# A change to a kernel

A Trainium2 kernel in raw Bass. Each change is traced through the code before it is run; then its result is given, and at the end why.

## The inputs

From the reference program:

~~~python
kernel_name = 'mk_adaln_d1_jaxref_r8_c0fe92'
~~~

The reference program's inputs, by name, type and shape:

~~~text
L0_attn_hidden_states: float32 [1, 2048, 512]
L0_attn_W_in: float32 [2048, 512]
L0_attn_conv_w: float32 [1024, 4]
L0_attn_conv_b: float32 [1024]
L0_attn_Wx: float32 [64, 1024]
L0_attn_dt_ln_w: float32 [32]
L0_attn_b_ln_w: float32 [16]
L0_attn_c_ln_w: float32 [16]
L0_attn_Wdt: float32 [1024, 32]
L0_attn_dt_bias: float32 [1024]
L0_attn_A: float32 [1024, 16]
L0_attn_D_param: float32 [1024]
L0_attn_W_out: float32 [512, 1024]
L0_ffn_W: float32 [512, 512]
L0_ffn_b: float32 [512]
L0_ffn_A: float32 [512, 32]
L0_ffn_Bmat: float32 [32, 512]
L0_ffn_LiMEs: float32 [8, 32]
L0_c: float32 [1, 512]
L0_wmod: float32 [512, 3072]
~~~

## The kernel

This version passes the check below. Parts that the changes do not touch are left out, as marked.

~~~python
import concourse.bass as bass
from concourse import mybir
from contextlib import ExitStack
L, H, D, NS, R, K = 2048, 512, 1024, 16, 32, 4
E, RANK = 8, 32
P = 128
T = 256
NC = L // T
TT = T // P
DB = D // P
KT = H // P
HB = DB // 2
PAIRS = DB // 2
ITEMS = 2 * NS
BANKS = 2 * ITEMS
USES = 8
# ... lines 17 to 19 left out
class Chunk:
    def __init__(self, k, turn, par):
        self.k, self.turn, self.par = k, turn, par
        self.links = {}
    def first(self):
        return isinstance(self.k, int) and self.k == 0
    def later(self, n):
        return not isinstance(self.k, int) or self.k >= n
def static(k):
    return Chunk(k, k // 2, k % 2)
def build(nc, x, w_in, conv_w, conv_b, w_x, dt_w, b_w, c_w, w_dt, dt_bias, a_neg, d_par, w_out,
# ... lines 31 to 35 left out
    with ExitStack() as ctx:
        def sb(name, *shape):
            return ctx.enter_context(nc.sbuf_tensor(name, list(shape), f32))
        def bank(name):
            return ctx.enter_context(nc.psum_tensor(name, [P, 512], f32))
        def sem(name):
            return ctx.enter_context(nc.semaphore(name))
        win = sb("win", P, KT, 2 * D)
        wx = sb("wx", P, DB, XP)
        wdt = sb("wdt", R, D)
        wout = sb("wout", P, DB, H)
        fw = sb("fw", P, KT, H)
        fw8 = sb("fw8", P, KT, E)
        fa = sb("fa", P, KT, RANK)
# ... lines 50 to 54 left out
        an = sb("an", P, NS, DB)
        cw = sb("cw", P, DB, K)
        cb = sb("cb", P, DB)
        dtb = sb("dtb", P, DB)
        dp = sb("dp", P, DB)
# ... lines 60 to 62 left out
        cnd = sb("cnd", P, KT)
        cnt = sb("cnt", P, 2, KT)
        mcol = sb("mcol", P, 4, KT)
        ident = sb("ident", P, P)
        ones = sb("ones", P, P)
        diag_d = sb("diag_d", P, DB, P)
        odd = sb("odd", P, 1)
        xt = [sb(f"xt{i}", P, TT, H) for i in range(2)]
        ht_in = [sb(f"ht_in{i}", P, KT, T) for i in range(2)]
        upre = sb("upre", P, DB, K - 1 + T)
        ub = sb("ub", P, DB, T)
        se = [sb(f"se{i}", P, 2, T) for i in range(2)]
        unused = sb("unused", P, 1)
# ... lines 76 to 87 left out
        delta = [sb(f"delta{i}", P, DB, T) for i in range(2)]
        du = [sb(f"du{i}", P, DB, T) for i in range(2)]
        brow = [sb(f"brow{i}", P, GROUP, T) for i in range(2)]
        drive = [sb(f"drive{i}", P, HB, T) for i in range(2)]
        st = [sb(f"st{i}", P, HB, T) for i in range(2)]
# ... lines 93 to 98 stand in the diff
        cbc = se[0][:].rearrange("p a t -> p (a t)").rearrange("p (k m) -> p k m", k=KT)
        gbc = xr
        bst = sb("bst", P, TT, 6)
        bmv = sb("bmv", P, TT, 2)
        brs = sb("brs", P, TT, 2)
# ... lines 104 to 120 left out
        bp = [bank(f"bp{i}") for i in range(2)]
        def nothing(c, p):
            pass
        def two(b):
            return (b if isinstance(b, bass.AP) else b[:, :]).rearrange("p (a t) -> p a t", a=2)
        w_loaded = [sem(f"w_loaded{i}") for i in range(4)]
# ... lines 127 to 136 left out
        setup_v = sem("setup_v")
        x_in = [sem(f"x_in{i}") for i in range(2)]
        f_full = [sem(f"f_full{i}") for i in range(2)]
        f_used = [sem(f"f_used{i}") for i in range(2)]
# ... lines 141 to 149 stand in the diff
        f_mrstd = sem("f_mrstd")
        f_bc = sem("f_bc")
        f_ln = sem("f_ln")
        f_du = sem("f_du")
# ... lines 154 to 159 left out
        scan_done = sem("scan_done")
        drive_ready = sem("drive_ready")
        carry_saved = sem("carry_saved")
        st_turned = sem("st_turned")
# ... lines 164 to 170 stand in the diff
        xr_in = sem("xr_in")
        r_var = sem("r_var")
        r_rstd = sem("r_rstd")
# ... lines 174 to 178 left out
        t_act = sem("t_act")
        t_pe = sem("t_pe")
        t_red = sem("t_red")
# ... lines 182 to 190 stand in the diff
            def __call__(self, c, ins, wait=True):
                n = c.links[self.s.name] = c.links.get(self.s.name, 0) + 1
                ins.then_inc(self.s, 1)
# ... lines 194 to 200 left out
        w_all = [16 * 10, 16, 16, 16 * 7]
        TAIL_W, TAIL_WT = 19, 5
        wt_all = [ub[0:E, 2 * q:2 * q + 2, :].rearrange("p a b -> p (a b)") for q in range(4)]
        block = ctx.enter_context(nc.Block())
        def over_chunks(eng, front, scan, back, gates):
            c0 = static(0)
            for p in range(ITEMS):
                front(c0, p)
            def chunk(c, prev, nxt):
                for p in range(ITEMS):
# ... lines 211 to 218 left out
            with eng.Fori(0, NC // 2 - 2) as m:
                c = [Chunk(2 * m + 1, m, 1), Chunk(2 * m + 2, m + 1, 0), Chunk(2 * m + 3, m + 1, 1),
                     Chunk(2 * m + 4, m + 2, 0)]
                chunk(c[1], c[0], c[2])
                chunk(c[2], c[1], c[3])
            chunk(static(NC - 2), static(NC - 3), static(NC - 1))
            last = static(NC - 1)
            chunk(last, static(NC - 2), None)
            return last
        @block.sync
        def _(sp):
            def load(dst, src, s):
                sp.dma_start(dst, src).then_inc(s, 16)
            def value(e):
                return e if isinstance(e, int) else sp.snap(e)
# ... lines 234 to 236 left out
            for j in (0, 1):
                load(spots[j][:].rearrange("p a b -> p (a b)").rearrange("p (k n) -> p k n", k=KT),
# ... lines 239 to 241 left out
            load(bw[:], b_w[None, :].broadcast_to([P, NS]), w_loaded[0])
            load(cwt[:], c_w[None, :].broadcast_to([P, NS]), w_loaded[0])
            for dst, src in ((dtw, dt_w), (an, a_neg), (cw, conv_w), (cb, conv_b), (dtb, dt_bias),
                             (dp, d_par), (wx, w_x), (wdt, w_dt)):
                load(dst[:], src, w_loaded[0])
            load(win[:, :, 0:D], w_in[:, :, 0:D], w_loaded[1])
            for j in (2, 3, 4, 5):
                load(spots[j][:].rearrange("p a b -> p (a b)").rearrange("p (k n) -> p k n", k=KT),
                     mods[j], mod_loaded)
            load(win[:, :, D:2 * D], w_in[:, :, D:2 * D], w_loaded[2])
            for dst, src in ((wout, w_out), (fw, ffn_w), (fa, ffn_a), (fb, ffn_b), (bm, bmat),
                             (lim, limes), (limt, limes_t)):
                load(dst[:], src, w_loaded[3])
# ... lines 255 to 268 stand in the diff
                if p == 0:
                    rows(c, 0)
                    rows(c, 1)
                elif p % (2 * GROUP) == 0 and p + 2 * GROUP < ITEMS:
                    rows(c, p // (2 * GROUP) + 1)
            def rows(c, g):
                if g == 0:
                    sp.wait_ge(b_out, 16 * c.k + 16)
                if g >= 2 or c.later(1):
                    sp.wait_ge(drive_ready, ITEMS * c.k + 2 * GROUP * (g - 1))
                load(brow[g % 2][:], b_dram[c.par, GROUP * g:GROUP * (g + 1), :][None].broadcast_to([P, GROUP, T]),
                     brow_in[g % 2])
            def back(c, p):
                if p == 0:
                    at = value(c.k * T)
                    if c.later(1):
                        sp.wait_ge(base_out, 16 * c.k)
# ... lines 286 to 293 stand in the diff
            last = over_chunks(sp, front, scan, back, nothing)
            for p in range(ITEMS):
                back(last, p)
            sp.wait_ge(base_out, 16 * NC)
            sp.wait_ge(y_added, BANKS * NC)
# ... lines 299 to 305 left out
        def _(pe):
            def mm(o, a, b, start=True, stop=True):
                return nc.tensor.matmul(o, a, b, start=start, stop=stop)
# ... lines 309 to 311 left out
            wm = [s[:].rearrange("p a b -> p (a b)").rearrange("p (k n) -> p k n", k=KT) for s in spots]
            for g, j in enumerate((0, 1, 3, 4)):
                for m in range(KT):
                    for q in range(KT):
                        last = mm(bp[0][:, g * KT + m:g * KT + m + 1], wm[j][:, q, m * P:(m + 1) * P],
                                  cnt[:, 1, q:q + 1], q == 0, q == KT - 1)
            last.then_inc(mod_full, 1)
            pe.wait_ge(cond_bc, 1)
            for g, j in enumerate((2, 5)):
                for q in range(KT):
                    last = mm(fp[g][:, :], cbc[:, q, :], wm[j][:, q, :], q == 0, q == KT - 1)
            last.then_inc(mod_full, 1)
            pe.wait_ge(mod_made, 3)
            pe.wait_ge(const_made, 3)
# ... lines 326 to 336 stand in the diff
                        for j in range(2):
                            for tt in range(TT):
                                last = nc.tensor.transpose(
# ... lines 340 to 348 stand in the diff
                            pe.wait_ge(w_loaded[1], 16)
                    if j == 0:
                        free(c, i % 2, 1 + i // 2)
                    for q in range(KT):
                        last = mm(two(fp[i % 2])[:, j, :], win[:, q, (2 * i + j) * P:(2 * i + j + 1) * P],
# ... lines 354 to 361 stand in the diff
                    for tt in range(TT):
                        free(c, tt, 3 + h)
                        for j in range(HB):
# ... lines 365 to 386 stand in the diff
                    free(c, b, 6 + i // 2)
                    for j in range(2):
                        last = mm(two(fp[b])[:, j, :], wdt[:, (2 * i + j) * P:(2 * i + j + 1) * P], dt_t[:])
                    last.then_inc(f_full[b], 1)
            def scan(c, p):
                item, h = ITEMS * c.k + p, p % 2
                pe.wait_ge(scan_done, 2 * item + 2)
                for tt in range(TT):
                    if p or c.later(1):
# ... lines 396 to 399 left out
                    last.then_inc(st_turned, 1)
            def back(c, p):
                if p < PAIRS:
# ... lines 403 to 447 stand in the diff
                        mm(bp[0][:, tt * E:(tt + 1) * E], ones[0:1, :], fb8[:], False, True)
# ... lines 449 to 470 stand in the diff
            pe.wait_ge(t_link, TAIL_W)
            pe.wait_ge(f_used[0], USES * NC)
            pe.wait_ge(f_used[1], USES * NC)
            banks = [fp[0], fp[1], decay[0], decay[1]]
            for q in range(4):
                for i in range(4):
# ... lines 477 to 484 stand in the diff
            for i in range(L // P):
                if i % 4 == 0:
                    pe.wait_ge(t_link, TAIL_W + i // 4 + 1)
                if i >= 4:
                    pe.wait_ge(out_ready, i - 3)
                mm(banks[i % 4][:, :], zall[:, i * P:(i + 1) * P], bm[:]).then_inc(t_pe, 1)
        @block.scalar
        def _(act):
            A = nc.scalar.activation
            nc.scalar.preload_act_table_set("natural_log_exp_and_others")
            act.wait_ge(mod_loaded, 16 * 7)
            A(cnt[:, 0, :], cnd[:], ACT.Exp, scale=-1.0).then_inc(cond_e, 1)
            act.wait_ge(mod_full, 2)
            for g in range(2):
                A(gbc[:, g, :], fp[g][:, :], ACT.Abs).then_inc(mod_abs, 1)
            act.wait_ge(w_loaded[0], w_all[0])
            act.wait_ge(mod_made, 2)
            flink = Links(act, f_alink, F_ALINKS)
            rlink = Links(act, r_alink, R_ALINKS)
# ... lines 504 to 517 stand in the diff
                            q = 2 * b + j
# ... lines 519 to 561 stand in the diff
                    if c.later(2):
                        act.wait_ge(decay_ready, BANKS * (k - 1))
                        act.wait_ge(drive_ready, ITEMS * (k - 1))
                    for j in range(2):
                        m = 2 * i + j
                        A(e[:, m, :], two(fp[b])[:, j, :], ACT.Abs, bias=dtb[:, m:m + 1])
                        last = A(dl[:, m, :], two(fp[b])[:, j, :], ACT.Relu, bias=dtb[:, m:m + 1])
                    last.then_inc(f_used[b], 1)
                    act.wait_ge(f_used[b], USES * k + 7 + i // 2)
                    s = slice(2 * i, 2 * i + 2)
                    flink(c, A(e[:, s, :], e[:, s, :], ACT.Exp, scale=-1.0))
                    A(e[:, s, :], e[:, s, :], ACT.Ln, bias=1.0).then_inc(f_ln, 1)
                if p == ITEMS - 1:
                    flink.close(c)
            def scan(c, p):
                n, h = divmod(p, 2)
                if n == 0:
                    act.wait_ge(f_du, PAIRS * c.k + 2 * h + 2)
                for b in range(2):
                    if p or c.later(1):
                        act.wait_ge(scan_done, BANKS * c.k + 2 * p + b - 1)
                    for j in range(2):
                        m = HB * h + 2 * b + j
                        last = A(two(decay[b])[:, j, :], delta[c.par][:, m, :], ACT.Exp,
                                 scale=an[:, n, m:m + 1])
# ... lines 587 to 627 stand in the diff
            for p in range(ITEMS):
                back(last_c, p)
            act.wait_ge(r_used[0], USES * NC)
            act.wait_ge(r_used[1], USES * NC)
            A(tw[0][:], hs[:], ACT.Abs, scale=odd[:]).then_inc(t_act, 1)
            A(tw[1][:], ds[:], ACT.Abs, scale=odd[:]).then_inc(t_act, 1)
            act.wait_ge(t_link, 8)
            A(tw[2][:], tw[2][:], ACT.Exp).then_inc(t_act, 1)
            act.wait_ge(t_link, 13)
            A(tw[3][:], tw[3][:], ACT.Exp, scale=-2.0).then_inc(t_act, 1)
            act.wait_ge(t_act, 4)
            A(tw[3][:], tw[3][:], ACT.Identity, bias=1.0).then_inc(t_act, 1)
            banks = [fp[0], fp[1], decay[0], decay[1]]
            for q in range(4):
                act.wait_ge(t_pe, q + 1)
                A(wt_all[q], banks[q][0:E, :], ACT.Copy).then_inc(t_act, 1)
        @block.gpsimd
        def _(gp):
# ... lines 646 to 651 left out
            G.memset(upre[:, :, 0:K - 1], 0.0)
            G.memset(carry[:], 0.0).then_inc(const_made, 1)
            gp.wait_ge(const_made, 3)
            gp.wait_ge(w_loaded[0], w_all[0])
            for i in range(DB):
                G.tensor_scalar(diag_d[:, i, :], ident[:], dp[:, i:i + 1], 1.0, ALU.mult, ALU.mult)
            G.tensor_scalar(wdt[:], wdt[:], dtw[:], 1.0, ALU.mult, ALU.mult).then_inc(folded, 1)
            glink = Links(gp, f_glink, F_GLINKS)
            def fold():
                gp.wait_ge(w_loaded[3], w_all[3])
# ... lines 662 to 664 left out
                gp.wait_ge(folded, 2)
                G.tensor_tensor(wout[:], wout[:], gbc[:, 0:1, :].broadcast_to([P, DB, H]), ALU.mult)
                G.tensor_tensor(fw[:], fw[:], gbc[:, 1:2, :].broadcast_to([P, KT, H]), ALU.mult)
# ... lines 668 to 675 stand in the diff
                    G.tensor_tensor(du[c.par][:, s, :], delta[c.par][:, s, :], ub[:, s, :],
                                    ALU.mult).then_inc(f_du, 1)
                if p == ITEMS - 1:
                    glink.close(c)
            def scan(c, p):
                n, h = divmod(p, 2)
                item = ITEMS * c.k + p
# ... lines 683 to 685 left out
                if n == 0:
                    gp.wait_ge(f_du, PAIRS * c.k + 2 * h + 2)
                if n or c.later(1):
                    gp.wait_ge(scan_done, 2 * item - 2)
                G.tensor_tensor(drive[h][:], du[c.par][:, HB * h:HB * (h + 1), :],
                                brow[(n // GROUP) % 2][:, n % GROUP:n % GROUP + 1, :].broadcast_to([P, HB, T]),
                                ALU.mult).then_inc(drive_ready, 1)
                if n or c.later(1):
                    m = n - 1 if n else NS - 1
                    G.tensor_copy(carry[:, m, HB * h:HB * (h + 1)], st[h][:, :, T - 1]).then_inc(carry_saved, 1)
                if c.first() and p == 4:
# ... lines 697 to 701 left out
        def _(dve):
            V = nc.vector
            steps = [0]
            def link0(ins):
                steps[0] += 1
                ins.then_inc(setup_v, 1)
# ... lines 708 to 711 left out
            link0(V.tensor_scalar(cnt[:, 0, :], cnt[:, 0, :], 1.0, None, ALU.add))
            link0(V.reciprocal(cnt[:, 0, :], cnt[:, 0, :]))
            V.tensor_tensor(cnt[:, 1, :], cnt[:, 0, :], cnd[:], ALU.mult).then_inc(cond_u, 1)
            dve.wait_ge(cond_u, 1)
            for q in range(KT):
                last = V.tensor_scalar(cbc[:, q, :], ones[:], cnt[:, 1, q:q + 1], None, ALU.mult)
            last.then_inc(cond_bc, 1)
            dve.wait_ge(mod_full, 2)
            mv = bp[0][:, 0:4 * KT].rearrange("p (g m) -> p g m", g=4)
            V.tensor_copy(mcol[:], mv).then_inc(mod_made, 1)
            dve.wait_ge(mod_made, 1)
            for g in (1, 3):
                last = V.tensor_scalar(mcol[:, g, :], mcol[:, g, :], 1.0, None, ALU.add)
            last.then_inc(mod_made, 1)
            dve.wait_ge(mod_abs, 2)
            for g in range(2):
                V.tensor_scalar(gbc[:, g, :], gbc[:, g, :], 0.25, None, ALU.max)
                link0(V.tensor_scalar(y[:, 2 * g:2 * g + 2, :], two(fp[g]), 0.0, 2.0, ALU.is_ge, ALU.mult))
                last = V.scalar_tensor_tensor(two(gbc[:, g, :]), y[:, 2 * g:2 * g + 2, :], -1.0, two(gbc[:, g, :]), ALU.add, ALU.mult)
            last.then_inc(mod_made, 1)
            flink = Links(dve, f_vlink, F_VLINKS)
            rlink = Links(dve, r_vlink, R_VLINKS)
            def front(c, p):
                k = c.k
                if p == 0:
                    dve.wait_ge(x_in[c.par], 16 * c.turn + 16)
                    for tt in range(TT):
                        flink(c, V.bn_stats(fst[:, tt, :], xt[c.par][:, tt, :]), tt == TT - 1)
                    V.memset(unused[:], 0.0)
# ... lines 741 to 783 stand in the diff
                    flink(c, V.tensor_tensor(ssq[:], ssm[:], ssm[:], ALU.mult))
                    V.reduce_sum(ms[:, :, 0], ssq[:, :, 0:R], AX)
# ... lines 786 to 792 stand in the diff
                    if c.later(2):
                        dve.wait_ge(y_added, BANKS * (k - 1))
                    for tt in range(TT):
                        V.tensor_scalar(dtn[:, tt, :], ssm[:, tt, 0:R], mr[:, tt, 0:1], None, ALU.mult)
                        V.scalar_tensor_tensor(bn[:, tt, :], ssm[:, tt, R:R + NS], mr[:, tt, 1:2], bw[:],
                                               ALU.mult, ALU.mult)
                        last = V.scalar_tensor_tensor(cn[c.par][:, tt, :], ssm[:, tt, R + NS:], mr[:, tt, 2:3],
                                                      cwt[:], ALU.mult, ALU.mult)
                    last.then_inc(f_bc, 1)
                    flink.close(c)
            def add_states(k, par, n, h):
                item = ITEMS * k + 2 * n + h
                for tt in range(TT):
# ... lines 806 to 808 left out
                    else:
                        dve.wait_ge(f_used[tt], USES * k + 4 + h)
                        dve.wait_ge(f_bc, k + 1)
                    o = acc[par][:, tt, h * 512:(h + 1) * 512]
                    V.scalar_tensor_tensor(o, stt[tt][:, :], cn[par][:, tt, n:n + 1], o, ALU.mult,
                                           ALU.add).then_inc(y_added, 1)
            def scan(c, p):
                n, h = divmod(p, 2)
                item = ITEMS * c.k + p
                dve.wait_ge(drive_ready, item + 1)
                if n or c.later(1):
                    dve.wait_ge(st_turned, 2 * item - 2)
                    dve.wait_ge(carry_saved, item - 1)
                elif h == 0:
                    dve.wait_ge(const_made, 3)
                for b in range(2):
                    dve.wait_ge(decay_ready, 2 * item + b + 1)
                    for j in range(2):
                        m = 2 * b + j
                        last = V.tensor_tensor_scan(st[h][:, m, :], two(decay[b])[:, j, :], drive[h][:, m, :],
                                                    carry[:, n, HB * h + m:HB * h + m + 1], ALU.mult, ALU.add)
                    last.then_inc(scan_done, 1)
                if p:
                    add_states(c.k, c.par, *divmod(p - 1, 2))
                elif c.later(1):
                    add_states(c.k - 1, 1 - c.par, NS - 1, 1)
            def back(c, p):
# ... lines 836 to 876 stand in the diff
                back(last_c, p)
            t = [0]
            def tl(ins):
                t[0] += 1
                ins.then_inc(t_link, 1)
# ... lines 882 to 888 left out
            tl(V.tensor_scalar(tmr[:], tmr[:], 1e-6, 2.0, ALU.max, ALU.mult))
            tl(V.reciprocal(tmr[:], tmr[:]))
            tl(V.tensor_scalar(tw[2][:], ds[:], tmr[:, 1:2], None, ALU.mult))
            tl(V.scalar_tensor_tensor(tw[2][:], hs[:], tmr[:, 0:1], tw[2][:], ALU.mult, ALU.add))
# ... lines 893 to 897 left out
            tl(V.tensor_tensor(tw[2][:], tw[2][:], each(tm[:, 1, :]), ALU.mult))
# ... lines 899 to 904 left out
            tl(V.tensor_tensor(tw[2][:], tw[2][:], tw[3][:], ALU.mult))
            tl(V.reduce_sum(tm[:, 2, :], tw[2][:], AX))
            tl(V.tensor_scalar(tm[:, 2, :], tm[:, 2, :], 1e-9, None, ALU.add))
            tl(V.reciprocal(tm[:, 2, :], tm[:, 2, :]))
            tl(V.tensor_tensor(tw[0][:], tw[2][:], each(tm[:, 2, :]), ALU.mult))
            assert t[0] == TAIL_W, t[0]
            pbanks = [bp[0], bp[1], stt[0], stt[1]]
            for q in range(4):
# ... lines 913 to 915 left out
                V.scalar_tensor_tensor(z, z, 0.5, pm, ALU.mult, ALU.mult).then_inc(t_link, 1)
            dve.wait_ge(base_in, 16 * len(base_tiles))
            banks = [fp[0], fp[1], decay[0], decay[1]]
            for i in range(lt):
                dve.wait_ge(t_pe, 8 + i + 1)
                o = base_tiles[i // 4][:, i % 4, :]
                V.tensor_tensor(o, banks[i % 4][:, :], o, ALU.add).then_inc(out_ready, 1)
INS = ["x", "w_in", "conv_w", "conv_b", "w_x", "dt_w", "b_w", "c_w", "w_dt", "dt_bias", "a_neg", "d_par", "w_out",
       "ffn_w", "ffn_b", "ffn_a", "bmat", "limes", "limes_t", "cond", "wmod"]
def kernel(**inputs):
# ... lines 926 to 933 left out
    at = "L0_attn_"
    data = {
        "x": v[at + "hidden_states"],
        "w_in": tiles(v[at + "W_in"].T),
        "conv_w": tiles(v[at + "conv_w"]),
        "conv_b": column(v[at + "conv_b"]),
        "w_x": tiles(v[at + "Wx"].T),
        "dt_w": v[at + "dt_ln_w"][:, None],
# ... lines 942 to 967 left out
~~~

## The check

Each version is built for the chip and then run in the instruction-level simulator with its race detector on. The run must end, and the outputs must be finite and agree with the reference within bounds. A version can fail by a data race, a semaphore race, a deadlock, NaN or inf, wrong values, a read of memory that it has not written, or a refusal by the build. The simulator fills memory that was never written with NaN and refuses most reads of bytes that still belong to an earlier tile.

## Change 1, to the kernel above

~~~diff
--- before.py
+++ after.py
@@ -93,6 +93,7 @@
         carry = sb("carry", P, NS, DB)
         acc = [sb(f"acc{i}", P, TT, D) for i in range(2)]
         y = sb("y", P, DB, T)
+        ge = [sb(f"ge{i}", P, 2, T) for i in range(2)]
         xr = sb("xr", P, TT, H)
         x2 = xt
         h2t = [t[:].rearrange("p a h -> p (a h)").rearrange("p (q t) -> p q t", q=KT) for t in xt]
@@ -141,9 +142,8 @@
         f_var = sem("f_var")
         f_rstd = sem("f_rstd")
         f_xn = sem("f_xn")
+        f_tap = sem("f_tap")
         f_conv = sem("f_conv")
-        f_e = sem("f_e")
-        f_cut = sem("f_cut")
         f_s = sem("f_s")
         f_u = sem("f_u")
         f_ms = sem("f_ms")
@@ -164,7 +164,7 @@
         y_added = sem("y_added")
         r_full = [sem(f"r_full{i}") for i in range(2)]
         r_used = [sem(f"r_used{i}") for i in range(2)]
-        g_e = sem("g_e")
+        g_y = sem("g_y")
         g_cut = sem("g_cut")
         g_s = sem("g_s")
         g_alink = sem("g_alink")
@@ -182,9 +182,15 @@
         base_in = sem("base_in")
         out_done = sem("out_done")
         GATE_USES = PAIRS // 2
-        BIG = 2.0 ** 60
-        F_VLINKS, F_ALINKS, F_GLINKS = 23, 10, 4
-        R_VLINKS, R_ALINKS, G_ALINKS = 5, 1, PAIRS
+        def before(c, use):
+            last = isinstance(c.k, int) and c.k == NC - 1
+            return USES * c.k + GATE_USES + use + (GATE_USES if use >= 3 and not last else 0)
+        def before_gates(c, use):
+            return use if c.first() else USES * c.k - 3 + use
+        Y, ATTN, NORM, LIN, ADAPT = 0, 2, 3, 4, 5
+        LEAST = -41.0
+        F_VLINKS, F_ALINKS, F_GLINKS = 31, 14, 4
+        R_VLINKS, R_ALINKS, G_ALINKS = 5, 1, 2 * PAIRS
         class Links:
             def __init__(self, eng, s, per):
                 self.eng, self.s, self.per = eng, s, per
@@ -255,14 +261,14 @@
             def front(c, p):
                 if p == 0 and c.later(2):
                     if c.later(3):
-                        at, done = value(c.k * T), value(USES * (c.k - 3) + GATE_USES + 4)
+                        at, done = value(c.k * T), value(before(Chunk(c.k - 3, 0, 0), NORM) + 1)
                         sp.wait_ge(r_full[1], done)
                     else:
                         at = c.k * T
                         sp.wait_ge(f_full[1], 1)
                     load(xt[c.par][:], x[0, bass.ds(at, T), :].rearrange("(t p) h -> p t h", p=P),
                          x_in[c.par])
-                if p == 22:
+                if p == 25:
                     sp.wait_ge(f_used[1], USES * c.k + 6)
                     load(b_dram[c.par], b_t[:], b_out)
             def scan(c, p):
@@ -286,8 +292,8 @@
                     else:
                         sp.wait_ge(folded, 3)
                     load(xr[:], x[0, bass.ds(at, T), :].rearrange("(t p) h -> p t h", p=P), xr_in)
-                if p == 24:
-                    at, done = value(c.k * T), value(USES * c.k + GATE_USES + 5)
+                if p == 31:
+                    at, done = value(c.k * T), value(before(c, LIN) + 1)
                     for s in r_used:
                         sp.wait_ge(s, done)
                     load(base_dram[bass.ds(at, T), :].rearrange("(t p) h -> p t h", p=P), xr[:], base_out)
@@ -326,11 +332,11 @@
             def free(c, b, u):
                 if u or c.later(1):
                     pe.wait_ge(f_used[b], USES * c.k + u)
-            def rfree(c, b, u):
-                if u or c.later(1):
-                    pe.wait_ge(r_used[b], USES * c.k + u)
+            def rfree(b, uses):
+                if not isinstance(uses, int) or uses:
+                    pe.wait_ge(r_used[b], uses)
             def front(c, p):
-                if p == 2:
+                if p == 3:
                     pe.wait_ge(f_xn, c.k + 1)
                     for b in range(2):
                         free(c, b, 0)
@@ -340,9 +346,9 @@
                                     two(fp[b])[:, j, tt * P:(tt + 1) * P],
                                     xt[c.par][:, tt, (2 * b + j) * P:(2 * b + j + 1) * P], ident[:])
                         last.then_inc(f_full[b], 1)
-                if 4 <= p < 4 + DB:
-                    i, j = divmod(p - 4, 2)
-                    if p == 4:
+                if 5 <= p < 5 + DB:
+                    i, j = divmod(p - 5, 2)
+                    if p == 5:
                         pe.wait_ge(f_used[0], USES * c.k + 1)
                         pe.wait_ge(f_used[1], USES * c.k + 1)
                         if c.first():
@@ -354,8 +360,8 @@
                                   ht_in[c.par][:, q, :], q == 0, q == KT - 1)
                     if j:
                         last.then_inc(f_full[i % 2], 1)
-                if p in (14, 17):
-                    h = (p - 14) // 3
+                if p in (15, 19):
+                    h = (p - 15) // 4
                     pe.wait_ge(f_u, PAIRS * c.k + 2 * h + 2)
                     if c.first() and h == 0:
                         pe.wait_ge(folded, 1)
@@ -365,22 +371,22 @@
                             last = mm(fp[tt][:, j * P:(j + 1) * P], ub[:, HB * h + j, tt * P:(tt + 1) * P],
                                       diag_d[:, HB * h + j, :])
                         last.then_inc(f_full[tt], 1)
-                if p == 18:
+                if p == 20:
                     free(c, 0, 5)
                     for tt in range(TT):
                         for i in range(DB):
                             last = mm(fp[0][:, tt * XP:(tt + 1) * XP], ub[:, i, tt * P:(tt + 1) * P], wx[:, i, :],
                                       i == 0, i == DB - 1)
                     last.then_inc(f_full[0], 1)
-                if p == 21:
+                if p == 24:
                     pe.wait_ge(f_bc, c.k + 1)
                     free(c, 1, 5)
                     for tt in range(TT):
                         nc.tensor.transpose(fp[1][0:R, tt * P:(tt + 1) * P], dtn[:, tt, :], ident[:])
                         last = nc.tensor.transpose(fp[1][0:NS, T + tt * P:T + (tt + 1) * P], bn[:, tt, :], ident[:])
                     last.then_inc(f_full[1], 1)
-                if 23 <= p < 23 + PAIRS:
-                    i = p - 23
+                if 26 <= p < 26 + PAIRS:
+                    i = p - 26
                     b = i % 2
                     if i == 0:
                         pe.wait_ge(f_used[1], USES * c.k + 6)
@@ -403,45 +409,45 @@
                     i = p
                     if i == 0:
                         pe.wait_ge(y_added, BANKS * c.k + BANKS)
-                    rfree(c, i % 2, GATE_USES + i // 2)
+                    rfree(i % 2, before(c, Y + i // 2))
                     for j in range(2):
                         for tt in range(TT):
                             last = nc.tensor.transpose(
                                 two(bp[i % 2])[:, j, tt * P:(tt + 1) * P],
                                 acc[c.par][:, tt, (2 * i + j) * P:(2 * i + j + 1) * P], ident[:])
                     last.then_inc(r_full[i % 2], 1)
-                if 8 <= p < 16:
-                    if p == 8:
-                        pe.wait_ge(r_used[0], USES * c.k + GATE_USES + 2)
-                        pe.wait_ge(r_used[1], USES * c.k + GATE_USES + 2)
+                if 6 <= p < 14:
+                    if p == 6:
+                        rfree(0, before(c, ATTN))
+                        rfree(1, before(c, ATTN))
                         if c.first():
                             pe.wait_ge(folded, 3)
-                    tt, part = divmod(p - 8, 4)
+                    tt, part = divmod(p - 6, 4)
                     for i in (2 * part, 2 * part + 1):
                         last = mm(bp[tt][:, :], y[:, i, tt * P:(tt + 1) * P], wout[:, i, :], i == 0, i == DB - 1)
                     if part == 3:
                         last.then_inc(r_full[tt], 1)
-                if p == 18:
+                if p == 23:
                     pe.wait_ge(r_xn, c.k + 1)
                     for b in range(2):
-                        rfree(c, b, GATE_USES + 3)
+                        rfree(b, before(c, NORM))
                         for j in range(2):
                             for tt in range(TT):
                                 last = nc.tensor.transpose(
                                     two(bp[b])[:, j, tt * P:(tt + 1) * P],
                                     x2[1 - c.par][:, tt, (2 * b + j) * P:(2 * b + j + 1) * P], ident[:])
                         last.then_inc(r_full[b], 1)
-                if 20 <= p < 24:
-                    if p == 20:
-                        pe.wait_ge(r_used[0], USES * c.k + GATE_USES + 4)
-                        pe.wait_ge(r_used[1], USES * c.k + GATE_USES + 4)
-                    tt, part = divmod(p - 20, 2)
+                if 25 <= p < 29:
+                    if p == 25:
+                        rfree(0, before(c, LIN))
+                        rfree(1, before(c, LIN))
+                    tt, part = divmod(p - 25, 2)
                     for q in (2 * part, 2 * part + 1):
                         mm(bp[tt][:, :], h2t[c.par][:, q, tt * P:(tt + 1) * P], fw[:, q, :], q == 0, False)
                     if part:
                         mm(bp[tt][:, :], ones[0:1, :], fb[:], False, True).then_inc(r_full[tt], 1)
-                if p == 24:
-                    rfree(c, 0, GATE_USES + 5)
+                if p == 29:
+                    rfree(0, before(c, ADAPT))
                     for tt in range(TT):
                         for q in range(KT):
                             mm(bp[0][:, tt * E:(tt + 1) * E], h2t[c.par][:, q, tt * P:(tt + 1) * P], fw8[:, q, :], q == 0, False)
@@ -449,22 +455,24 @@
                     for q in range(KT):
                         last = mm(bp[0][0:RANK, T:2 * T], fa[:, q, :], h2t[c.par][:, q, :], q == 0, q == KT - 1)
                     last.then_inc(r_full[0], 1)
-                if p == 26:
-                    pe.wait_ge(r_used[0], USES * c.k + GATE_USES + 6)
-                    rfree(c, 1, GATE_USES + 5)
+                if p == 31:
+                    rfree(0, before(c, ADAPT) + 1)
+                    rfree(1, before(c, ADAPT))
                     for tt in range(TT):
                         last = mm(bp[1][:, tt * E:(tt + 1) * E], zk[:, tt * P:(tt + 1) * P], limt[:])
                     last.then_inc(r_full[1], 1)
             def gates(c, p):
-                for i in {25: (0,), 27: (1,), 29: (2,), 30: (3,)}.get(p, ()):
-                    if c.first() and i == 0:
+                if 14 <= p < 14 + DB:
+                    i, j = divmod(p - 14, 2)
+                    if c.first() and p == 14:
                         pe.wait_ge(w_loaded[2], 16)
-                    rfree(c, i % 2, i // 2)
-                    for j in range(2):
-                        for q in range(KT):
-                            last = mm(two(bp[i % 2])[:, j, :], win[:, q, D + (2 * i + j) * P:D + (2 * i + j + 1) * P],
-                                      ht_in[c.par][:, q, :], q == 0, q == KT - 1)
-                    last.then_inc(r_full[i % 2], 1)
+                    if j == 0:
+                        rfree(i % 2, before_gates(c, i // 2))
+                    for q in range(KT):
+                        last = mm(two(bp[i % 2])[:, j, :], win[:, q, D + (2 * i + j) * P:D + (2 * i + j + 1) * P],
+                                  ht_in[c.par][:, q, :], q == 0, q == KT - 1)
+                    if j:
+                        last.then_inc(r_full[i % 2], 1)
             last_c = over_chunks(pe, front, scan, back, gates)
             for p in range(ITEMS):
                 back(last_c, p)
@@ -477,8 +485,8 @@
                     last = nc.tensor.transpose(banks[q][0:E, i * P:(i + 1) * P], tw[0][:, 4 * q + i, :], ident[:])
                 last.then_inc(t_pe, 1)
             pbanks = [bp[0], bp[1], stt[0], stt[1]]
-            pe.wait_ge(r_used[0], USES * NC)
-            pe.wait_ge(r_used[1], USES * NC)
+            rfree(0, USES * NC)
+            rfree(1, USES * NC)
             for q in range(4):
                 pe.wait_ge(t_act, TAIL_WT + q + 1)
                 mm(pbanks[q][0:RANK, :], lim[:], wt_all[q]).then_inc(t_pe, 1)
@@ -504,14 +512,14 @@
             glink = Links(act, g_alink, G_ALINKS)
             def front(c, p):
                 k = c.k
-                if p == 0:
+                if p == 1:
                     act.wait_ge(f_var, k + 1)
                     flink(c, A(frs[:, :, 0], fmv[:, :, 1], ACT.Ln))
                     A(frs[:, :, 0], frs[:, :, 0], ACT.Exp, scale=-0.5).then_inc(f_rstd, 1)
-                if p == 3:
+                if p == 4:
                     if c.later(2):
                         for b in range(2):
-                            act.wait_ge(r_full[b], USES * (k - 2) + GATE_USES)
+                            act.wait_ge(r_full[b], before_gates(Chunk(k - 2, 0, 0), GATE_USES))
                     for b in range(2):
                         act.wait_ge(f_full[b], USES * k + 1)
                         for j in range(2):
@@ -519,43 +527,38 @@
                             last = A(ht_in[c.par][:, q, :], two(fp[b])[:, j, :], ACT.Identity,
                                      scale=mcol[:, 1, q:q + 1], bias=mcol[:, 0, q:q + 1])
                         last.then_inc(f_used[b], 1)
-                if p in (6, 8, 10, 12):
-                    i = (p - 6) // 2
+                if p in (7, 9, 11, 13):
+                    i = (p - 7) // 2
                     act.wait_ge(f_full[i % 2], USES * k + 2 + i // 2)
                     if c.later(1):
                         act.wait_ge(f_conv, PAIRS * (k - 1) + i + 1)
                     else:
                         act.wait_ge(const_made, 3)
                     A(upre[:, 2 * i:2 * i + 2, K - 1:], two(fp[i % 2]), ACT.Copy).then_inc(f_used[i % 2], 1)
-                if p in (8, 10, 12, 14):
-                    i = (p - 8) // 2
+                if p in (11, 13, 15, 17):
+                    i = (p - 11) // 2
                     act.wait_ge(f_conv, PAIRS * k + i + 1)
-                    if i >= 2 or c.later(1):
-                        act.wait_ge(f_u, PAIRS * k + i - 1)
-                    A(se[i % 2][:], ub[:, 2 * i:2 * i + 2, :], ACT.Exp, scale=-1.0).then_inc(f_e, 1)
-                if p in (9, 11, 13, 15):
-                    i = (p - 9) // 2
-                    act.wait_ge(f_cut, PAIRS * k + i + 1)
+                    flink(c, A(se[i % 2][:], se[i % 2][:], ACT.Exp, scale=-1.0))
                     flink(c, A(se[i % 2][:], se[i % 2][:], ACT.Ln, bias=1.0))
                     A(se[i % 2][:], se[i % 2][:], ACT.Exp, scale=-1.0).then_inc(f_s, 1)
-                if p in (15, 18):
-                    h = (p - 15) // 3
+                if p in (16, 20):
+                    h = (p - 16) // 4
                     for tt in range(TT):
                         act.wait_ge(f_full[tt], USES * k + 4 + h)
                         A(acc[c.par][:, tt, h * 512:(h + 1) * 512], fp[tt][:, :], ACT.Copy).then_inc(f_used[tt], 1)
-                if p == 20:
+                if p == 22:
                     act.wait_ge(f_ms, k + 1)
                     flink(c, A(mr[:], ms[:], ACT.Ln))
                     A(mr[:], mr[:], ACT.Exp, scale=-0.5).then_inc(f_mrstd, 1)
-                if p == 22:
+                if p == 25:
                     act.wait_ge(f_full[1], USES * k + 6)
                     if c.later(1):
                         act.wait_ge(f_full[1], USES * k)
                         act.wait_ge(b_out, 16 * k)
                     A(dt_t[:], fp[1][0:R, 0:T], ACT.Copy)
                     A(b_t[:], fp[1][0:NS, T:2 * T], ACT.Copy).then_inc(f_used[1], 1)
-                if 24 <= p < 24 + PAIRS:
-                    i = p - 24
+                if 27 <= p < 27 + PAIRS:
+                    i = p - 27
                     b = i % 2
                     dl, e = delta[c.par], du[c.par]
                     act.wait_ge(f_full[b], USES * k + 7 + i // 2)
@@ -587,41 +590,43 @@
                     last.then_inc(decay_ready, 1)
             def back(c, p):
                 k = c.k
-                if p == 17:
+                if p == 16:
                     act.wait_ge(r_var, k + 1)
                     rlink(c, A(brs[:, :, 0], bmv[:, :, 1], ACT.Ln))
                     A(brs[:, :, 0], brs[:, :, 0], ACT.Exp, scale=-0.5).then_inc(r_rstd, 1)
-                if p == 19:
+                if p == 24:
                     for b in range(2):
-                        act.wait_ge(r_full[b], USES * k + GATE_USES + 4)
+                        act.wait_ge(r_full[b], before(c, NORM) + 1)
                         for j in range(2):
                             q = 2 * b + j
                             last = A(h2t[c.par][:, q, :], two(bp[b])[:, j, :], ACT.Identity,
                                      scale=mcol[:, 3, q:q + 1], bias=mcol[:, 2, q:q + 1])
                         last.then_inc(r_used[b], 1)
-                if p == 25:
-                    act.wait_ge(r_full[0], USES * k + GATE_USES + 6)
+                if p == 30:
+                    act.wait_ge(r_full[0], before(c, ADAPT) + 1)
                     if c.later(1):
-                        act.wait_ge(r_full[1], USES * k)
+                        act.wait_ge(r_full[1], before(c, Y))
                     A(hs[:, bass.ds(TT * k, TT), :], bp[0][:, 0:TT * E].rearrange("p (a b) -> p a b", a=TT), ACT.Copy)
                     A(zall[:, bass.ds(T * k, T)], bp[0][0:RANK, T:2 * T], ACT.Copy)
                     A(zk[:], bp[0][0:RANK, T:2 * T], ACT.Copy).then_inc(r_used[0], 1)
-                if p == 27:
-                    act.wait_ge(r_full[1], USES * k + GATE_USES + 6)
+                if p == 31:
+                    act.wait_ge(r_full[1], before(c, ADAPT) + 1)
                     A(ds[:, bass.ds(TT * k, TT), :], bp[1][:, 0:TT * E].rearrange("p (a b) -> p a b", a=TT),
                       ACT.Copy).then_inc(r_used[1], 1)
                     rlink.close(c)
             def gates(c, p):
                 k = c.k
-                for i in {26: (0,), 28: (1,), 30: (2,), 31: (3,)}.get(p, ()):
-                    act.wait_ge(r_full[i % 2], USES * k + i // 2 + 1)
+                if p in (16, 18, 20, 22):
+                    i = (p - 16) // 2
                     s = slice(2 * i, 2 * i + 2)
-                    A(y[:, s, :], two(bp[i % 2]), ACT.Exp, scale=-1.0).then_inc(g_e, 1)
-                for i in {27: (0,), 29: (1,), 31: (2, 3)}.get(p, ()):
-                    s = slice(2 * i, 2 * i + 2)
+                    act.wait_ge(r_full[i % 2], before_gates(c, i // 2) + 1)
+                    A(y[:, s, :], two(bp[i % 2]), ACT.Copy).then_inc(r_used[i % 2], 1)
+                if p in (19, 21, 23, 25):
+                    i = (p - 19) // 2
                     act.wait_ge(g_cut, PAIRS * k + i + 1)
-                    glink(c, A(y[:, s, :], y[:, s, :], ACT.Ln, bias=1.0))
-                    A(y[:, s, :], y[:, s, :], ACT.Exp, scale=-1.0).then_inc(g_s, 1)
+                    glink(c, A(ge[i % 2][:], ge[i % 2][:], ACT.Exp, scale=-1.0))
+                    glink(c, A(ge[i % 2][:], ge[i % 2][:], ACT.Ln, bias=1.0))
+                    A(ge[i % 2][:], ge[i % 2][:], ACT.Exp, scale=-1.0).then_inc(g_s, 1)
                 if p == ITEMS - 1:
                     glink.close(c)
             last_c = over_chunks(act, front, scan, back, gates)
@@ -668,8 +673,8 @@
                 G.tensor_tensor(fb[:], fb[:], gbc[0:1, 1, :], ALU.mult)
                 G.tensor_tensor(bm[:], bm[:], gbc[0:RANK, 1, :], ALU.mult).then_inc(folded, 1)
             def front(c, p):
-                if 26 <= p < 26 + PAIRS:
-                    i = p - 26
+                if 28 <= p < 28 + PAIRS:
+                    i = p - 28
                     s = slice(2 * i, 2 * i + 2)
                     gp.wait_ge(f_ln, PAIRS * c.k + i + 1)
                     glink(c, G.tensor_tensor(delta[c.par][:, s, :], delta[c.par][:, s, :], du[c.par][:, s, :], ALU.add))
@@ -741,43 +746,44 @@
                     for tt in range(TT):
                         flink(c, V.bn_aggr(fmv[:, tt, :], fst[:, tt, :]), tt == TT - 1)
                     V.tensor_scalar(fmv[:, :, 1], fmv[:, :, 1], 1e-5, None, ALU.add).then_inc(f_var, 1)
-                if p == 1:
+                if p == 2:
                     dve.wait_ge(f_rstd, k + 1)
                     flink(c, V.scalar_tensor_tensor(frs[:, :, 1], fmv[:, :, 0], -1.0, frs[:, :, 0], ALU.mult, ALU.mult))
                     for tt in range(TT):
                         last = V.tensor_scalar(xt[c.par][:, tt, :], xt[c.par][:, tt, :], frs[:, tt, 0:1],
                                                frs[:, tt, 1:2], ALU.mult, ALU.add)
                     last.then_inc(f_xn, 1)
-                if p in (7, 9, 11, 13):
-                    i = (p - 7) // 2
-                    dve.wait_ge(f_used[i % 2], USES * k + 2 + i // 2)
-                    if c.later(1):
-                        dve.wait_ge(f_du, PAIRS * (k - 1) + i + 1)
-                        dve.wait_ge(f_full[0], USES * (k - 1) + 6)
-                    elif i == 0:
-                        dve.wait_ge(w_loaded[0], w_all[0])
-                    for q in range(K):
-                        for j in range(2):
-                            m = 2 * i + j
-                            src = upre[:, m, q:q + T]
-                            if q == 0:
-                                ins = V.tensor_scalar(ub[:, m, :], src, cw[:, m, 0:1], cb[:, m:m + 1], ALU.mult, ALU.add)
-                            else:
-                                ins = V.scalar_tensor_tensor(ub[:, m, :], src, cw[:, m, q:q + 1], ub[:, m, :],
-                                                             ALU.mult, ALU.add)
-                            if j == 1:
-                                flink(c, ins)
-                    V.tensor_copy(upre[:, 2 * i:2 * i + 2, 0:K - 1], upre[:, 2 * i:2 * i + 2, T:T + K - 1]).then_inc(f_conv, 1)
-                if p in (8, 10, 12, 14):
-                    i = (p - 8) // 2
-                    dve.wait_ge(f_e, PAIRS * k + i + 1)
-                    V.tensor_scalar(se[i % 2][:], se[i % 2][:], BIG, None, ALU.min).then_inc(f_cut, 1)
-                if p in (10, 12, 14, 16):
-                    i = (p - 10) // 2
+                if 8 <= p < 8 + DB:
+                    i, j = divmod(p - 8, 2)
+                    m = 2 * i + j
+                    if j == 0:
+                        dve.wait_ge(f_used[i % 2], USES * k + 2 + i // 2)
+                        if c.later(1):
+                            dve.wait_ge(f_du, PAIRS * (k - 1) + i + 1)
+                            dve.wait_ge(f_full[0], USES * (k - 1) + 6)
+                        elif i == 0:
+                            dve.wait_ge(w_loaded[0], w_all[0])
+                        if i >= 2 or c.later(1):
+                            dve.wait_ge(f_u, PAIRS * k + i - 1)
+                    flink(c, V.tensor_scalar(ub[:, m, :], upre[:, m, 0:T], cw[:, m, 0:1], cb[:, m:m + 1],
+                                             ALU.mult, ALU.add))
+                    for q in range(1, K):
+                        ins = V.scalar_tensor_tensor(ub[:, m, :], upre[:, m, q:q + T], cw[:, m, q:q + 1], ub[:, m, :],
+                                                     ALU.mult, ALU.add)
+                        if q < K - 1:
+                            flink(c, ins)
+                    ins.then_inc(f_tap, 1)
+                    dve.wait_ge(f_tap, DB * k + m + 1)
+                    V.tensor_copy(upre[:, m, 0:K - 1], upre[:, m, T:T + K - 1])
+                    ins = V.tensor_scalar(se[i % 2][:, j, :], ub[:, m, :], LEAST, None, ALU.max)
+                    if j:
+                        ins.then_inc(f_conv, 1)
+                if p in (12, 14, 16, 18):
+                    i = (p - 12) // 2
                     s = slice(2 * i, 2 * i + 2)
                     dve.wait_ge(f_s, PAIRS * k + i + 1)
                     V.tensor_tensor(ub[:, s, :], ub[:, s, :], se[i % 2][:], ALU.mult).then_inc(f_u, 1)
-                if p == 19:
+                if p == 21:
                     dve.wait_ge(f_full[0], USES * k + 6)
                     V.tensor_copy(ssm[:], fp[0][:, 0:TT * XP].rearrange("p (a b) -> p a b", a=TT)).then_inc(f_used[0], 1)
                     dve.wait_ge(f_used[0], USES * k + 6)
@@ -786,7 +792,7 @@
                     flink(c, V.reduce_sum(ms[:, :, 1:3], ssq[:, :, R:].rearrange("p a (g b) -> p a g b", g=2), AX))
                     V.tensor_scalar(ms[:, :, 0], ms[:, :, 0], 1.0 / R, 1e-6, ALU.mult, ALU.add)
                     V.tensor_scalar(ms[:, :, 1:3], ms[:, :, 1:3], 1.0 / NS, 1e-6, ALU.mult, ALU.add).then_inc(f_ms, 1)
-                if p == 20:
+                if p == 23:
                     dve.wait_ge(f_mrstd, k + 1)
                     if c.later(1):
                         dve.wait_ge(f_full[1], USES * (k - 1) + 6)
@@ -836,41 +842,49 @@
                 k = c.k
                 if 1 <= p < 1 + PAIRS:
                     i = p - 1
-                    dve.wait_ge(r_full[i % 2], USES * k + GATE_USES + i // 2 + 1)
+                    dve.wait_ge(r_full[i % 2], before(c, Y + i // 2) + 1)
+                    dve.wait_ge(g_y, PAIRS * k + i + 1)
                     s = slice(2 * i, 2 * i + 2)
                     V.tensor_tensor(y[:, s, :], two(bp[i % 2]), y[:, s, :], ALU.mult).then_inc(r_used[i % 2], 1)
-                if p == 16:
-                    dve.wait_ge(xr_in, 16 * k + 16)
-                    for tt in range(TT):
-                        dve.wait_ge(r_full[tt], USES * k + GATE_USES + 3)
-                        V.tensor_tensor(xr[:, tt, :], bp[tt][:, :], xr[:, tt, :], ALU.add).then_inc(r_used[tt], 1)
-                    for tt in range(TT):
-                        dve.wait_ge(r_used[tt], USES * k + GATE_USES + 3)
-                        rlink(c, V.bn_stats(bst[:, tt, :], xr[:, tt, :]), tt == TT - 1)
-                    V.memset(unused[:], 0.0)
-                    for tt in range(TT):
-                        rlink(c, V.bn_aggr(bmv[:, tt, :], bst[:, tt, :]), tt == TT - 1)
-                    V.tensor_scalar(bmv[:, :, 1], bmv[:, :, 1], 1e-5, None, ALU.add).then_inc(r_var, 1)
+                if p in (11, 15):
+                    tt = (p - 11) // 4
+                    if tt == 0:
+                        dve.wait_ge(xr_in, 16 * k + 16)
+                    dve.wait_ge(r_full[tt], before(c, ATTN) + 1)
+                    V.tensor_tensor(xr[:, tt, :], bp[tt][:, :], xr[:, tt, :], ALU.add).then_inc(r_used[tt], 1)
+                    dve.wait_ge(r_used[tt], before(c, ATTN) + 1)
+                    rlink(c, V.bn_stats(bst[:, tt, :], xr[:, tt, :]), tt == 1)
+                    if tt:
+                        V.memset(unused[:], 0.0)
+                        for t2 in range(TT):
+                            rlink(c, V.bn_aggr(bmv[:, t2, :], bst[:, t2, :]), t2 == TT - 1)
+                        V.tensor_scalar(bmv[:, :, 1], bmv[:, :, 1], 1e-5, None, ALU.add).then_inc(r_var, 1)
+                if p == 17:
                     dve.wait_ge(r_rstd, k + 1)
                     rlink(c, V.scalar_tensor_tensor(brs[:, :, 1], bmv[:, :, 0], -1.0, brs[:, :, 0], ALU.mult, ALU.mult))
                     for tt in range(TT):
-                        last = V.tensor_scalar(x2[1 - c.par][:, tt, :], xr[:, tt, :], brs[:, tt, 0:1], brs[:, tt, 1:2],
-                                               ALU.mult, ALU.add)
+                        last = V.tensor_scalar(x2[1 - c.par][:, tt, :], xr[:, tt, :], brs[:, tt, 0:1],
+                                               brs[:, tt, 1:2], ALU.mult, ALU.add)
                     last.then_inc(r_xn, 1)
-                if p == 24:
-                    for tt in range(TT):
-                        dve.wait_ge(r_full[tt], USES * k + GATE_USES + 5)
-                        V.tensor_tensor(xr[:, tt, :], bp[tt][:, :], xr[:, tt, :], ALU.add).then_inc(r_used[tt], 1)
+                if p in (28, 30):
+                    tt = (p - 28) // 2
+                    dve.wait_ge(r_full[tt], before(c, LIN) + 1)
+                    V.tensor_tensor(xr[:, tt, :], bp[tt][:, :], xr[:, tt, :], ALU.add).then_inc(r_used[tt], 1)
+                if p == ITEMS - 1:
                     rlink.close(c)
             def gates(c, p):
-                for i in {27: (0,), 29: (1,), 31: (2, 3)}.get(p, ()):
+                if p in (17, 19, 21, 23):
+                    i = (p - 17) // 2
                     s = slice(2 * i, 2 * i + 2)
-                    dve.wait_ge(g_e, PAIRS * c.k + i + 1)
-                    V.tensor_scalar(y[:, s, :], y[:, s, :], BIG, None, ALU.min).then_inc(g_cut, 1)
-                for i in {28: (0,), 30: (1,), 31: (2, 3)}.get(p, ()):
+                    dve.wait_ge(r_used[i % 2], before_gates(c, i // 2) + 1)
+                    if i >= 2 or c.later(1):
+                        dve.wait_ge(g_y, PAIRS * c.k + i - 1)
+                    V.tensor_scalar(ge[i % 2][:], y[:, s, :], LEAST, None, ALU.max).then_inc(g_cut, 1)
+                if p in (20, 22, 24, 26):
+                    i = (p - 20) // 2
                     s = slice(2 * i, 2 * i + 2)
                     dve.wait_ge(g_s, PAIRS * c.k + i + 1)
-                    V.tensor_tensor(y[:, s, :], two(bp[i % 2]), y[:, s, :], ALU.mult).then_inc(r_used[i % 2], 1)
+                    V.tensor_tensor(y[:, s, :], y[:, s, :], ge[i % 2][:], ALU.mult).then_inc(g_y, 1)
             last_c = over_chunks(dve, front, scan, back, gates)
             add_states(NC - 1, 1, NS - 1, 1)
             for p in range(ITEMS):
~~~

### Trace

1. Hunks in order.
 - Buffers: `ge0`, `ge1` are added, each `[P, 2, 256]` f32, 2 KiB per partition.
 - Semaphores: `f_e` and `f_cut` go, `f_tap` comes; `g_e` becomes `g_y`.
 - Helpers: `before`, `before_gates`, `LEAST` replace `BIG`; link totals become 31, 14, 4, 5, 1, 8.
 - Sync: the xt reload wait, the b_t store moved from p 22 to 25, and the base store moved from 24 to 31.
 - PE: `rfree` takes a count; the front moves to p 3, 5-12, 15/19, 20, 24, 26-29; back to 0-3, 6-13, 23, 25-28, 29, 31; gates to 14-21.
 - ACT: front at 1, 4, 7-13, 11-17, 16/20, 22, 25, 27-30; gates copy PSUM into `y`, then do three activations on `ge`.
 - GpSimd: front moves to p 28-31.
 - DVE: the convolution runs one block per p at 8-15, clamping into `se`; the product with `se` is at 12, 14, 16, 18; back is respread; gates clamp `y` into `ge` and multiply.

2. Link totals. DVE front: two `bn_stats`, two `bn_aggr` and one at p 2 make 5. Each of 8 convolution blocks links q = 0, 1, 2, making 24. The ssq product and one reduce add 2. The sum is 31, as `F_VLINKS` says. ACT front: 1 + 4*2 + 1 + 4 = 14. ACT gates: 2 per pair, four pairs, 8 = `2 * PAIRS`. DVE back: 2 + 2 + 1 = 5. All totals agree.

3. Do the new r_full/r_used counts match the real order on a bank? With gates at p 14-21 between ATTN (6-13) and NORM (23), iteration 0 has gates only: uses 0 and 1. Iteration 1 has back(0): Y at 2, 3, ATTN at 4, then gates(1) at 5, 6, then NORM 7, LIN 8, ADAPT 9.
 `before(0, Y)` is 0+2+0 = 2 and `before(0, ATTN)` is 4. `before_gates(1, 0)` is 8-3 = 5. `before(0, NORM)` is 2+3+2 = 7. Iteration 4: back(3) starts at 24+2 = 26, and gates(4) at 32-3 = 29 = 26+3. The last back, k = 7, has no gates between: 58 to 63, ending at 64 = `USES * NC`. The counts hold.

4. Can r_used be raised by two engines at once? ACT raises it for gates, NORM and ADAPT, DVE for Y, ATTN and LIN. Each PE reuse waits for the previous use's count, and each consumer waits for that use's r_full, so increments on one bank form one chain. That closes it.

5. The xt reload: `before(Chunk(c.k - 3, 0, 0), NORM) + 1` for k = 3 is 8. NORM of back(0) is use index 7, so count 8 means its transposes of x2, which is `xt[1]`, are done. Chunk 3 loads `xt[1]`. The slot agrees.

6. The front pipeline, chunk 0, called alone as `front(c0, p)` for each p.
 PE starts u-projection blocks at p 5-12, raising f_full for pair i at p 6, 8, 10, 12. ACT copies into `upre` at p 7, 9, 11, 13 and raises f_used. DVE pair i begins at p 8, 10, 12, 14. So f_used for pair 0 comes at ACT's p 7, pair 1 at 9. These producers sit earlier than their users.

7. The tap chain in DVE: taps 0, 1, 2 are linked, tap 3 raises f_tap, and `dve.wait_ge(f_tap, DB * k + m + 1)` follows, so the count for m = 0 in chunk 0 is 1. The carry copy into `upre[:, m, 0:K - 1]` and the clamp reading `ub` therefore come after tap 3 completes; as the Trainium skill warns for VectorE, queue order alone would not make the read-after-write safe. The clamp into `se` is its first write in this use; for pair 0 the old `cbc` view of `se[0]` was read by PE before `mod_full` reached 2, which DVE has waited for. No race here.

8. The reuse of `se[i % 2]`: who frees it? At j == 0 DVE runs
 `if i >= 2 or c.later(1): dve.wait_ge(f_u, PAIRS * k + i - 1)`.
 The only printed increment of f_u is DVE's own
 `V.tensor_tensor(ub[:, s, :], ub[:, s, :], se[i % 2][:], ALU.mult).then_inc(f_u, 1)` under `if p in (12, 14, 16, 18)`, with i = (p - 12) // 2.
 Is the increment issued before the wait in DVE's stream? By p for chunk 0:
 - p 8 (i 0, j 0): i < 2 and not later(1), no f_u wait.
 - p 9: j 1, f_conv becomes 1.
 - p 10 (i 1, j 0): no f_u wait.
 - p 11: f_conv becomes 2.
 - p 12: p - 8 = 4, so i = 2, j = 0. The wait is f_u >= 0 + 2 - 1 = 1.
 The pair-0 product, which makes f_u 1, is also at p 12: (12-12)//2 = 0. In `front` the block `if 8 <= p < 8 + DB` stands above the block `if p in (12, 14, 16, 18)`. So the wait precedes, on the same engine, the only instruction able to satisfy it.

9. Could something else raise f_u? PE only waits on it (`PAIRS * c.k + 2 * h + 2`). Four products per chunk match that count, so there is no spare producer. Is the wait on another engine's stream? It is `dve.wait_ge`, and VectorE's queue is strict FIFO in the Trainium skill, so the later multiply cannot pass it. ACT proceeds: at p 11 it waits f_conv >= 1, finishes pair 0 and raises f_s to 1, but DVE never reaches `dve.wait_ge(f_s, 1)`. ACT at p 15 then needs f_conv 3, which DVE cannot give; PE at p 15 needs f_u 2. Everything behind stops.
 In the removed code the ACT engine made this wait for `se`, so a DVE product later in DVE's stream could still meet it. Moving the wait to DVE put it in front of its own producer.

10. Later pieces, briefly. Gates have the same shape: DVE at p 21 (i 2) waits g_y >= 4k+1, raised by the product at p 20, an earlier p, so that one is met. Y waits g_y 4k+i+1, raised in the previous iteration. Operands: the ACT copy from PSUM to SBUF `y` and the SBUF-only clamps are legal.

11. Weighing: the counts, tap ordering and bank order all hold. The f_u wait at p 12 of the first chunk is unsatisfiable on every schedule, and accesses issued before it show no conflict. The forecast is a hang in the first front: DVE waits for f_u to reach 1 while its own later multiply holds that increment.

Verdict before the run: it deadlocks (chance of passing: 3 in 100).

### Result

The version deadlocked.

~~~text
DeadlockException: Deadlock detected!
simulate(): machine quiescent with 37 timeline(s) still parked — deadlock:
  core 0 I-4612: parked on SemWait { wait: SyncWait { sync_type: semaphore, id: 125, ant_name: Some("f_conv"), wait_mode: sem_ge_imm, wait_value: Some(3), wait_reg: None }, receive_overhead_ns: 8 }
  core 0 I-479: parked on SemWait { wait: SyncWait { sync_type: semaphore, id: 127, ant_name: Some("f_u"), wait_mode: sem_ge_imm, wait_value: Some(2), wait_reg: None }, receive_overhead_ns: 12 }
  core 0 I-7183: parked on SemWait { wait: SyncWait { sync_type: semaphore, id: 131, ant_name: Some("f_ln"), wait_mode: sem_ge_imm, wait_value: Some(1), wait_reg: None }, receive_overhead_ns: 35 }
[cut]
~~~

## Trying a fix

Step 8 found this fault. I-4612 is parked on `f_conv` 3 and I-479 on `f_u` 2, both behind DVE's `f_u` >= 1 at p 12; the list is cut. The pair-0 product must be issued before that wait.

~~~diff
--- before.py
+++ after.py
@@ -754,4 +754,9 @@
                                                frs[:, tt, 1:2], ALU.mult, ALU.add)
                     last.then_inc(f_xn, 1)
+                if p in (12, 14, 16, 18):
+                    i = (p - 12) // 2
+                    s = slice(2 * i, 2 * i + 2)
+                    dve.wait_ge(f_s, PAIRS * k + i + 1)
+                    V.tensor_tensor(ub[:, s, :], ub[:, s, :], se[i % 2][:], ALU.mult).then_inc(f_u, 1)
                 if 8 <= p < 8 + DB:
                     i, j = divmod(p - 8, 2)
@@ -779,9 +784,4 @@
                     if j:
                         ins.then_inc(f_conv, 1)
-                if p in (12, 14, 16, 18):
-                    i = (p - 12) // 2
-                    s = slice(2 * i, 2 * i + 2)
-                    dve.wait_ge(f_s, PAIRS * k + i + 1)
-                    V.tensor_tensor(ub[:, s, :], ub[:, s, :], se[i % 2][:], ALU.mult).then_inc(f_u, 1)
                 if p == 21:
                     dve.wait_ge(f_full[0], USES * k + 6)
~~~

At p 12 and 14 the products for pairs 0 and 1 now precede the waits for `f_u` 1 and 2. Their `f_s` comes from ACT at p 11 and 13, which needs `f_conv` from DVE at p 9 and 11, so no cycle remains there. Link totals and buffers are unchanged. The main risk is a fault hidden behind the hang, likely in the respread back, where PE and ACT now meet at p 31 and the order of calls is left out. Chance of passing: 86 in 100.

The patched version passed the check.

The run confirms the order fault of step 8 and shows no second one; the feared fault in the respread back did not appear. The patched version was not run on a chip. The patch cures the fault and keeps the wait and the change. At p 12 and 14 DVE now waits for `f_s` before that trip's taps. The `f_u` wait guards only the clamp's write of `se`, so it could also stand just before the clamp, with the product above it and below the taps (not run).

## Why change 1 failed

One engine's stream runs in program order: the kernel's code puts the wait and its increment on DVE, and the Trainium skill's PSUM page calls the VectorE queue strict FIFO. A wait there cannot be met by an instruction issued below it. Before the change the wait that freed `se` stood on ACT, while DVE made the product, so DVE could go on to raise the semaphore. A chip would hang as well (not run).

The trace in hindsight. The forecast of a hang was right, and steps 8 and 9 decided it. The result settles the ACT and PE parking values that step 9 predicted. The bank counts of step 3 are not tested by this deadlock; the patched version keeps those lines, and its run met no failure there.

To carry over. When a change leaves a wait on the only engine that raises its semaphore, run that engine's stream by hand from the first trip where the wait is active and check that enough increments to meet it are issued above it, in the same step or in an earlier one.
